# Mixer and routing block: semaphore seeding and wait thresholds for the residual, SiLU and x1-store chains, and moving the zero-fill of the expert slots to the Pool queue with a shared counter

A Trainium2 kernel in raw Bass, reviewed for correctness before it was run.

## The reference

~~~python
import numpy as np
import jax
import jax.numpy as jnp
def _softmax(x, axis=-1):
    return jax.nn.softmax(x, axis=axis)
def _gelu(x):
    return jax.nn.gelu(x, approximate=True)
def _silu(x):
    return jax.nn.silu(x)
def _sigmoid(x):
    return jax.nn.sigmoid(x)
def _layernorm(x, axis=-1, eps=1e-05):
    m = jnp.mean(x, axis=axis, keepdims=True)
    v = jnp.var(x, axis=axis, keepdims=True)
    return (x - m) / jnp.sqrt(v + eps)
def _scatter_add(tgt, idx, src, axis=0):
    return tgt.at[idx].add(src)
def _segment_sum(src, seg, n):
    return jax.ops.segment_sum(src, seg, n)
kernel_name = 'mk_seq_postln_d1_jaxref_r4_009a3d'
def setup_inputs(seed: int=0):
    np.random.seed(seed)
    _w = jnp.asarray
    def _L0_attn_setup():
        import jax, jax.numpy as jnp
        import numpy as np
        DIM = 256
        D_STATE = 16
        D_CONV = 4
        EXPAND = 2
        D_INNER = EXPAND * DIM
        BATCH = 4
        SEQ = 512
        def _reference_tuple_inner(x, in_proj_w, conv_w, x_proj_w, dt_proj_w, dt_proj_b, A_log, D, out_proj_w, norm_w, norm_b):
            Bsz, L, _ = x.shape
            shortcut = x
            mu = jnp.mean(x, axis=-1, keepdims=True)
            var = jnp.var(x, axis=-1, keepdims=True)
            h = (x - mu) / jnp.sqrt(var + 1e-05) * norm_w + norm_b
            h = h @ in_proj_w.T
            hp = jnp.pad(h, ((0, 0), (D_CONV - 1, 0), (0, 0)))
            h_conv = sum((hp[:, k:k + L, :] * conv_w[:, k] for k in range(D_CONV)))
            h = jax.nn.silu(h_conv)
            proj = h @ x_proj_w.T
            dt_in = proj[..., :1]
            B_param = proj[..., 1:1 + D_STATE]
            C_param = proj[..., 1 + D_STATE:]
            dt = jax.nn.softplus(dt_in @ dt_proj_w.T + dt_proj_b)
            A = -jnp.exp(A_log)
            def step(state, inp):
                dt_t, B_t, C_t, x_t = inp
                state = jnp.exp(A[None] * dt_t[:, :, None]) * state + B_t[:, None, :] * x_t[:, :, None]
                y = jnp.einsum('bnd,bd->bn', state, C_t) + D * x_t
                return (state, y)
            init = jnp.zeros((Bsz, D_INNER, D_STATE), x.dtype)
            xs = (jnp.swapaxes(dt, 0, 1), jnp.swapaxes(B_param, 0, 1), jnp.swapaxes(C_param, 0, 1), jnp.swapaxes(h, 0, 1))
            state, ys = jax.lax.scan(step, init, xs)
            y = jnp.swapaxes(ys, 0, 1)
            out = jax.nn.silu(y) @ out_proj_w.T + shortcut
            return (out, state)
        key = jax.random.key(seed)
        ks = jax.random.split(key, 9)
        n = lambda i, shape, scale=0.02: jax.random.normal(ks[i], shape, jnp.float32) * scale
        return {'x': jax.random.normal(ks[0], (BATCH, SEQ, DIM), jnp.float32), 'in_proj_w': n(1, (D_INNER, DIM)), 'conv_w': n(2, (D_INNER, D_CONV), 0.1), 'x_proj_w': n(3, (2 * D_STATE + 1, D_INNER)), 'dt_proj_w': n(4, (D_INNER, 1), 1.0), 'dt_proj_b': n(5, (D_INNER,), 0.1), 'A_log': jax.random.normal(ks[6], (D_INNER, D_STATE), jnp.float32), 'D': jnp.ones((D_INNER,), jnp.float32), 'out_proj_w': n(7, (DIM, D_INNER)), 'norm_w': jnp.ones((DIM,), jnp.float32), 'norm_b': jnp.zeros((DIM,), jnp.float32)}
    _L0_attn_in = _L0_attn_setup()
    def _L0_ffn_setup():
        import jax, jax.numpy as jnp
        import numpy as np
        B, S, D, H, E, K = (4, 512, 256, 1024, 8, 2)
        CAPACITY_FACTOR = 1.5
        C = int(CAPACITY_FACTOR * B * S * K / E)
        key = jax.random.key(seed)
        ks = jax.random.split(key, 6)
        x = jax.random.normal(ks[0], (B, S, D), dtype=jnp.float32)
        w_router = jax.random.normal(ks[1], (D, E), dtype=jnp.float32) * 0.02
        w1 = jax.random.normal(ks[2], (E, D, H), dtype=jnp.float32) * 0.02
        b1 = jnp.zeros((E, H), dtype=jnp.float32)
        w2 = jax.random.normal(ks[3], (E, H, D), dtype=jnp.float32) * 0.02
        b2 = jnp.zeros((E, D), dtype=jnp.float32)
        return {'x': x, 'w_router': w_router, 'w1': w1, 'b1': b1, 'w2': w2, 'b2': b2}
    _L0_ffn_in = _L0_ffn_setup()
    _d = {'L0_attn_x': _L0_attn_in['x'], 'L0_attn_in_proj_w': _L0_attn_in['in_proj_w'], 'L0_attn_conv_w': _L0_attn_in['conv_w'], 'L0_attn_x_proj_w': _L0_attn_in['x_proj_w'], 'L0_attn_dt_proj_w': _L0_attn_in['dt_proj_w'], 'L0_attn_dt_proj_b': _L0_attn_in['dt_proj_b'], 'L0_attn_A_log': _L0_attn_in['A_log'], 'L0_attn_D': _L0_attn_in['D'], 'L0_attn_out_proj_w': _L0_attn_in['out_proj_w'], 'L0_attn_norm_w': _L0_attn_in['norm_w'], 'L0_attn_norm_b': _L0_attn_in['norm_b'], 'L0_ffn_w_router': _L0_ffn_in['w_router'], 'L0_ffn_w1': _L0_ffn_in['w1'], 'L0_ffn_b1': _L0_ffn_in['b1'], 'L0_ffn_w2': _L0_ffn_in['w2'], 'L0_ffn_b2': _L0_ffn_in['b2']}
    _x0 = _d['L0_attn_x']
    _d['L0_attn_x'] = jax.random.normal(jax.random.fold_in(jax.random.key(seed), 1), (1, 4096, 256), dtype=_x0.dtype)
    del _x0
    return _d
def reference(L0_attn_x, L0_attn_in_proj_w, L0_attn_conv_w, L0_attn_x_proj_w, L0_attn_dt_proj_w, L0_attn_dt_proj_b, L0_attn_A_log, L0_attn_D, L0_attn_out_proj_w, L0_attn_norm_w, L0_attn_norm_b, L0_ffn_w_router, L0_ffn_w1, L0_ffn_b1, L0_ffn_w2, L0_ffn_b2):
    def _L0_attn_ref(x, in_proj_w, conv_w, x_proj_w, dt_proj_w, dt_proj_b, A_log, D, out_proj_w, norm_w, norm_b):
        import jax, jax.numpy as jnp
        import numpy as np
        DIM = 256
        D_STATE = 16
        D_CONV = 4
        EXPAND = 2
        D_INNER = EXPAND * DIM
        BATCH = 4
        SEQ = 512
        def _reference_tuple_inner(x, in_proj_w, conv_w, x_proj_w, dt_proj_w, dt_proj_b, A_log, D, out_proj_w, norm_w, norm_b):
            Bsz, L, _ = x.shape
            shortcut = x
            mu = jnp.mean(x, axis=-1, keepdims=True)
            var = jnp.var(x, axis=-1, keepdims=True)
            h = (x - mu) / jnp.sqrt(var + 1e-05) * norm_w + norm_b
            h = h @ in_proj_w.T
            hp = jnp.pad(h, ((0, 0), (D_CONV - 1, 0), (0, 0)))
            h_conv = sum((hp[:, k:k + L, :] * conv_w[:, k] for k in range(D_CONV)))
            h = jax.nn.silu(h_conv)
            proj = h @ x_proj_w.T
            dt_in = proj[..., :1]
            B_param = proj[..., 1:1 + D_STATE]
            C_param = proj[..., 1 + D_STATE:]
            dt = jax.nn.softplus(dt_in @ dt_proj_w.T + dt_proj_b)
            A = -jnp.exp(A_log)
            def step(state, inp):
                dt_t, B_t, C_t, x_t = inp
                state = jnp.exp(A[None] * dt_t[:, :, None]) * state + B_t[:, None, :] * x_t[:, :, None]
                y = jnp.einsum('bnd,bd->bn', state, C_t) + D * x_t
                return (state, y)
            init = jnp.zeros((Bsz, D_INNER, D_STATE), x.dtype)
            xs = (jnp.swapaxes(dt, 0, 1), jnp.swapaxes(B_param, 0, 1), jnp.swapaxes(C_param, 0, 1), jnp.swapaxes(h, 0, 1))
            state, ys = jax.lax.scan(step, init, xs)
            y = jnp.swapaxes(ys, 0, 1)
            out = jax.nn.silu(y) @ out_proj_w.T + shortcut
            return (out, state)
        return _reference_tuple_inner(x, in_proj_w, conv_w, x_proj_w, dt_proj_w, dt_proj_b, A_log, D, out_proj_w, norm_w, norm_b)[0]
    def _L0_ffn_ref(x, w_router, w1, b1, w2, b2):
        import jax, jax.numpy as jnp
        import numpy as np
        B, S, D, H, E, K = (4, 512, 256, 1024, 8, 2)
        CAPACITY_FACTOR = 1.5
        C = int(CAPACITY_FACTOR * B * S * K / E)
        Bs, Ss, Ds = x.shape
        N = Bs * Ss
        xf = x.reshape(N, Ds)
        logits = xf @ w_router
        probs = jax.nn.softmax(logits, axis=-1)
        gate, eidx = jax.lax.top_k(probs, K)
        gate = gate / jnp.sum(gate, axis=-1, keepdims=True)
        oh = jax.nn.one_hot(eidx, E, dtype=jnp.float32)
        ohf = oh.reshape(N * K, E)
        pos = jnp.cumsum(ohf, axis=0) - 1.0
        posk = jnp.sum(pos * ohf, axis=-1).reshape(N, K).astype(jnp.int32)
        keep = posk < C
        gate = gate * keep.astype(gate.dtype)
        e_flat = eidx.reshape(-1)
        p_flat = jnp.where(keep, posk, 0).reshape(-1)
        contrib = (xf[:, None, :] * keep[..., None].astype(xf.dtype)).reshape(N * K, Ds)
        expert_in = jnp.zeros((E, C, Ds), dtype=xf.dtype).at[e_flat, p_flat].add(contrib)
        h = jax.nn.relu(jnp.einsum('ecd,edh->ech', expert_in, w1) + b1[:, None, :])
        expert_out = jnp.einsum('ech,eho->eco', h, w2) + b2[:, None, :]
        tok = expert_out[e_flat, p_flat].reshape(N, K, -1)
        y = jnp.sum(tok * gate[..., None], axis=1)
        return y.reshape(Bs, Ss, -1)
    x = L0_attn_x
    x = _layernorm(x + _L0_attn_ref(x, L0_attn_in_proj_w, L0_attn_conv_w, L0_attn_x_proj_w, L0_attn_dt_proj_w, L0_attn_dt_proj_b, L0_attn_A_log, L0_attn_D, L0_attn_out_proj_w, L0_attn_norm_w, L0_attn_norm_b), axis=-1)
    x = _layernorm(x + _L0_ffn_ref(x, L0_ffn_w_router, L0_ffn_w1, L0_ffn_b1, L0_ffn_w2, L0_ffn_b2), axis=-1)
    return x
_drawn_inputs = setup_inputs
def setup_inputs(seed=0):
    import zlib
    import numpy as np
    out = dict(_drawn_inputs(seed))
    spreads = {'L0_attn_D': (1.0, 0.6),
     'L0_attn_norm_w': (1.0, 0.6),
     'L0_attn_norm_b': (0.0, 0.8),
     'L0_ffn_b1': (0.0, 0.289),
     'L0_ffn_b2': (0.0, 0.1)}
    factors = {'L0_attn_in_proj_w': 6.204,
     'L0_attn_conv_w': 8.0,
     'L0_attn_x_proj_w': 8.0,
     'L0_attn_dt_proj_w': 8.0,
     'L0_attn_dt_proj_b': 8.0,
     'L0_attn_A_log': 8.0,
     'L0_attn_out_proj_w': 6.863}
    for name, (base, spread) in spreads.items():
        noise = np.random.default_rng([zlib.crc32(name.encode()), seed]).standard_normal(out[name].shape)
        drawn = base * np.exp(spread * noise) if base else spread * noise
        out[name] = jnp.asarray(drawn.astype(out[name].dtype))
    for name, factor in factors.items():
        out[name] = (out[name] * factor).astype(out[name].dtype)
    return out
~~~

## The kernel before

This version passed the check below.

Parts that the change does not touch are left out, as marked.

~~~python
from contextlib import ExitStack
import concourse.bass as bass
from concourse import mybir
F32 = mybir.dt.float32
F32R = mybir.dt.float32r
U32 = mybir.dt.uint32
U8 = mybir.dt.uint8
ALU = mybir.AluOpType
ACT = mybir.ActivationFunctionType
AX = mybir.AxisListType
P = 128
L = 4096
D = 256
DI = 512
NS = 16
KC = 4
T = 512
NC = L // T
TJ = T // P
DB = DI // P
KD = D // P
UNITS = NS * DB
E = 8
H = 1024
HB = H // P
TOPK = 2
CAP = int(1.5 * 4 * 512 * TOPK / E)
CT = CAP // P
SLOTS = E * CAP
EPS = 1e-5
ROUTE = 35
N_PARAMS = 13
TINY = 2.0 ** -8
C_ID, C_TRI, C_ONE, C_RANK, C_BASE, C_TRASH, C_END = 0, 128, 256, 384, 416, 480, 544
A_USES = ["xT0", "xT1", "in0", "in1", "in2", "in3", "xp", "dtb"]
Q_USES = ["op0", "op1", "x1T0", "x1T1", "rt", "pos"]
ALL_USES = ["xT0", "xT1", "in0", "in1", "in2", "in3", "op0", "op1", "x1T0", "xp", "x1T1", "dtb", "rt", "pos"]
class Step:
    def __init__(self, c, par, a=True, scan=True, q=True):
        self.c, self.par, self.a, self.scan, self.q = c, par, a, scan, q
        self.uses = [u for u in ALL_USES if (a and u in A_USES) or (q and u in Q_USES)]
        if not q:
            self.base = len(A_USES) * (c + 1)
        else:
            self.base = 2 * len(A_USES) + len(ALL_USES) * (c - 1)
            if not a and not scan:
                self.base = 2 * len(A_USES) + len(ALL_USES) * (NC - 2) + len(Q_USES)
    def before(self, use):
        return self.base + self.uses.index(use)
def steps_of(engine_loop, body):
    body(Step(-1, 1, scan=False, q=False))
    body(Step(0, 0, q=False))
    with engine_loop(1, NC - 2, 2) as c:
        body(Step(c, 1))
        body(Step(c + 1, 0))
    body(Step(NC - 1, (NC - 1) % 2, a=False))
    body(Step(NC, NC % 2, a=False, scan=False))
def wait(eng, sem, value):
    if not isinstance(value, int) or value > 0:
# ... lines 60 to 62 left out
def mixer_and_routing(nc, io, scr, gates, slot_of):
    with ExitStack() as ctx:
        def sb(name, shape, dt=F32):
            return ctx.enter_context(nc.sbuf_tensor(name, shape, dt))
        def ps(name, shape):
            return ctx.enter_context(nc.psum_tensor(name, shape, F32))
        def sem(name):
            return ctx.enter_context(nc.semaphore(name))
# ... lines 71 to 73 left out
        base8 = cst[:, C_BASE:C_BASE + 64].rearrange("p (k e) -> p k e", e=E)
        w_in = sb("w_in", [P, KD, DI])
        w_out = sb("w_out", [P, DB, D])
        w_x = sb("w_x", [P, DB, 2 * NS + 1])
        w_r = sb("w_r", [P, KD, E])
        sel_raw = sb("sel_raw", [2 * NS + 1, (NS + 1) * P])
        sel = sb("sel", [2 * NS + 1, (NS + 1) * P], F32R)
# ... lines 81 to 84 left out
        d_skip = sb("d_skip", [P, DB])
        n_w = sb("n_w", [P, KD])
        n_b = sb("n_b", [P, KD])
        neg_half = sb("neg_half", [P, TJ])
        zeros = sb("zeros", [P, 1024])
        xt = sb("xt", [P, TJ, D])
        st_a = sb("st_a", [P, TJ, 6])
# ... lines 92 to 94 left out
        xn = sb("xn", [P, TJ, D])
        xnT = sb("xnT", [P, KD, T])
        hin = sb("hin", [P, DB, T + KC - 1])
        cv = sb("cv", [P, DB, T])
# ... lines 99 to 114 left out
        st_q = sb("st_q", [P, TJ, 6])
        mv_q = sb("mv_q", [P, TJ, 2])
        ve_q = sb("ve_q", [P, TJ])
        rs_q = sb("rs_q", [P, TJ])
        x1 = sb("x1", [P, TJ, D])
        x1T = sb("x1T", [P, KD, T])
        mx = sb("mx", [P, TJ])
        lg = sb("lg", [P, TJ, E])
# ... lines 123 to 126 left out
        pr2 = sb("pr2", [P, TJ, E])
        pk = sb("pk", [P, TOPK, TJ])
        eq = sb("eq", [P, TJ, E])
        wr = sb("wr", [P, TJ, E])
        wm = sb("wm", [P, TJ])
        oh = sb("oh", [P, TOPK, TJ, E])
        hot = sb("hot", [P, TJ, E])
        hot_sum = sb("hot_sum", [P, E])
        hot_before = sb("hot_before", [P, E])
        po = sb("po", [P, TOPK * TJ, E])
        bo = sb("bo", [P, TOPK * TJ, E])
        pos_k = sb("pos_k", [P, TOPK * TJ])
        base_k = sb("base_k", [P, TOPK * TJ])
        keep = sb("keep", [P, TOPK * TJ])
        den = sb("den", [P, TJ])
        rden = sb("rden", [P, TJ])
        gk = sb("gk", [P, TOPK, TJ])
        kpos = sb("kpos", [P, TOPK * TJ])
        far = sb("far", [P, TOPK * TJ])
        sidx = sb("sidx", [P, TOPK * TJ], U32)
        y_ps = ps("y_ps", [P, DB, T])
        b_ps = ps("b_ps", [P, T])
        u_ps = ps("u_ps", [P, 2, T])
        m_ps = ps("m_ps", [P, T])
        passed = [sem(f"passed_{n}") for n in ("sp", "pool", "dve")]
        params = sem("params")
        setup = sem("setup")
        neg_set = sem("neg_set")
        pool_set = sem("pool_set")
        zeroed = sem("zeroed")
        x_in = sem("x_in")
        xr_in = sem("xr_in")
        c_out = sem("c_out")
        c_in = [sem("c_in0"), sem("c_in1")]
        x1_out = sem("x1_out")
        scattered = sem("scattered")
        filled = sem("filled")
        stat_a = sem("stat_a")
        rstd_a = sem("rstd_a")
        xnT_set = sem("xnT_set")
        hin_set = sem("hin_set")
        conv = sem("conv")
        halo = sem("halo")
        h_set = sem("h_set")
        bc_set = sem("bc_set")
        z_set = sem("z_set")
        soft = sem("soft")
        series = sem("series")
        dt_set = sem("dt_set")
        da_set = sem("da_set")
# ... lines 177 to 182 left out
        y_out = sem("y_out")
        y_silu = sem("y_silu")
        res = sem("res")
        rstd_q = sem("rstd_q")
        x1T_set = sem("x1T_set")
        route = sem("route")
        e_set = sem("e_set")
        block = ctx.enter_context(nc.Block())
        x_dram, expert_in, x1_dram, c_dram = io["x"], scr["expert_in"], scr["x1"], scr["c"]
        def tokens(c):
            return bass.ds(c * T, T)
        @block.sync
        def _(sp):
            for dst, src in ((cst[:, :], io["consts"]), (w_in[:, :, :], io["w_in"].rearrange("(k p) n -> p k n", p=P)),
                             (w_out[:, :, :], io["w_out"].rearrange("(k p) n -> p k n", p=P)),
                             (w_x[:, :, :], io["w_x"].rearrange("(k p) n -> p k n", p=P)),
                             (w_r[:, :, :], io["w_router"].rearrange("(k p) n -> p k n", p=P)),
                             (sel_raw[:, :], io["sel"]),
                             (a_neg[:, :, :], io["a_log"].rearrange("(k p) n -> p k n", p=P)),
                             (conv_w[:, :, :], io["conv_w"].rearrange("(k p) n -> p k n", p=P)),
                             (dt_w[:, :], io["dt_w"]), (dt_b[:, :], io["dt_b"]), (d_skip[:, :], io["d_skip"]),
                             (n_w[:, :], io["n_w"]), (n_b[:, :], io["n_b"])):
                sp.dma_start(dst, src).then_inc(params, 16)
            sp.wait_ge(pool_set, 2)
            rows = SLOTS // P
            slots = expert_in[0:SLOTS, :].rearrange("(p r) d -> p (r d)", r=rows)
            for k in range(rows * D // 1024):
                sp.dma_start(slots[:, k * 1024:(k + 1) * 1024], zeros[:, :]).then_inc(zeroed, 16)
            def c_rows(c, q):
                wait(sp, prod_set, c * UNITS + 16 * (q - 1))
                sp.dma_start(c_row[:, q % 2, :, :], c_dram[4 * q:4 * q + 4, tokens(c)].partition_broadcast(P)
                             ).then_inc(c_in[q % 2], 16)
            def body(s):
                c = s.c
                if s.a:
                    wait(sp, stat_a, 3 * (c + 1))
                    sp.dma_start(xt[:, :, :], x_dram[tokens(c + 1), :].rearrange("(j p) d -> p j d", p=P)
                                 ).then_inc(x_in, 16)
                if s.q:
                    wait(sp, res, 5 * (c - 1))
                    sp.dma_start(xr[:, :, :], x_dram[tokens(c - 1), :].rearrange("(j p) d -> p j d", p=P)
                                 ).then_inc(xr_in, 16)
                if s.scan:
                    c_rows(c, 1)
                    c_rows(c, 2)
                if s.q:
                    sp.wait_ge(res, 5 * c)
                    sp.dma_start(x1_dram[tokens(c - 1), :].rearrange("(j p) d -> p j d", p=P), x1[:, :, :]
                                 ).then_inc(x1_out, 16)
                if s.scan:
                    c_rows(c, 3)
                if s.a:
                    sp.wait_ge(bc_set, 3 * (c + 1) + 1)
                    hold(sp, passed[0])
                    sp.dma_start(c_dram[:, tokens(c + 1)], bcf[NS + 1:2 * NS + 1, :]).then_inc(c_out, 16)
                    sp.wait_ge(c_out, 16 * (c + 2))
                    c_rows(c + 1, 0)
            steps_of(sp.Fori, body)
            sp.wait_ge(zeroed, 16 * (rows * D // 1024))
            sp.wait_ge(x1_out, 16 * NC)
        @block.gpsimd
        def _(pool):
            pool.memset(neg_half[:, :], -0.5).then_inc(pool_set, 1)
            pool.memset(zeros[:, :], 0.0).then_inc(pool_set, 1)
            pool.memset(carry[:, :, :], 0.0).then_inc(pool_set, 1)
            pool.memset(hot_before[:, :], 0.0).then_inc(pool_set, 1)
            pool.memset(hot_sum[:, :], 0.0).then_inc(pool_set, 1)
            pool.memset(hin[:, :, 0:KC - 1], 0.0).then_inc(pool_set, 1)
            def unit(s, u):
                n, db = divmod(u, DB)
                g = s.c * UNITS + u
                if u % 16 == 0:
                    q = n // 4
                    pool.wait_ge(c_in[q % 2], 16 * (2 * s.c + q // 2 + 1))
                pool.wait_ge(scan, g + 1)
                wait(pool, summed, g - 3)
                pool.tensor_tensor(prod[:, u % 4, :], state[:, n % 2, db, :], c_row[:, (n // 4) % 2, n % 4, :],
                                   ALU.mult).then_inc(prod_set, 1)
            def rstd(src, ve, rs, done, ready, need, k):
                pool.wait_ge(ready, need)
                hold(pool, passed[1])
                pool.tensor_scalar(ve[:, :], src[:, :, 1], EPS, None, ALU.add).then_inc(done, 1)
                pool.wait_ge(done, 2 * k + 1)
                pool.tensor_tensor(rs[:, :], ve[:, :], neg_half[:, :], ALU.pow).then_inc(done, 1)
            def softplus_series(s):
                c = s.c
                pool.wait_ge(soft, 3 * (c + 1) + 2)
                wait(pool, dt_set, 3 * (c + 1))
                hold(pool, passed[1])
                pool.tensor_scalar(ser[:, :, :], ez[:, :, :], -0.5, 1.0, ALU.mult, ALU.add).then_inc(series, 1)
                pool.wait_ge(series, 2 * (c + 1) + 1)
                pool.tensor_tensor(ser[:, :, :], ser[:, :, :], ez[:, :, :], ALU.mult).then_inc(series, 1)
            def scatter(s):
                c = s.c
                pool.wait_ge(route, ROUTE * c)
                pool.wait_ge(zeroed, 16 * (SLOTS // P * D // 1024))
                hold(pool, passed[1])
                for k in range(TOPK):
                    for j in range(TJ):
                        col = k * TJ + j
                        pool.indirect_dma_start(expert_in[:, :], bass.IndirectOffsetOnAxis(sidx[:, col:col + 1], 0),
                                                x1[:, j, :], None).then_inc(scattered, 16)
            def body(s):
                for u in range(UNITS if s.scan else 1):
                    if s.scan:
                        unit(s, u)
                    if s.a and (u == 2 or not s.scan):
                        rstd(mv_a, ve_a, rs_a, rstd_a, stat_a, 3 * (s.c + 1) + 2, s.c + 1)
                    if s.q and (u == 33 or not s.scan):
                        rstd(mv_q, ve_q, rs_q, rstd_q, res, 5 * (s.c - 1) + 4, s.c - 1)
                    if s.a and (u == 55 or not s.scan):
                        softplus_series(s)
                    if s.q and (u == UNITS - 1 or not s.scan):
                        scatter(s)
            steps_of(pool.Fori, body)
            pool.wait_ge(scattered, 16 * TOPK * TJ * NC)
        @block.scalar
        def _(act):
            act.wait_ge(params, 16 * N_PARAMS)
            act.activation(a_neg[:, :, :], a_neg[:, :, :], ACT.Exp).then_inc(neg_set, 1)
            act.wait_ge(neg_set, 1)
            act.mul(a_neg[:, :, :], a_neg[:, :, :], -1.0).then_inc(neg_set, 1)
            act.wait_ge(neg_set, 2)
            def unit(s, u):
                n, db = divmod(u, DB)
                g = s.c * UNITS + u
                if u == 0:
                    act.wait_ge(dt_set, 3 * (s.c + 1))
                wait(act, scan, g - 3)
                act.activation(da[:, u % 4, :], dt[s.par][:, db, :], ACT.Exp, scale=a_neg[:, db, n:n + 1]
                               ).then_inc(da_set, 1)
            def take_xT(s, k):
                act.wait_ge(filled, s.before(f"xT{k}") + 1)
                act.activation(xnT[:, k, :], m_ps[:, :], ACT.Identity, scale=n_w[:, k:k + 1], bias=n_b[:, k:k + 1]
                               ).then_inc(xnT_set, 1)
            def take_in(s, db):
                if db == 0:
                    wait(act, halo, s.c + 1)
                    act.wait_ge(pool_set, 6)
                act.wait_ge(filled, s.before(f"in{db}") + 1)
                act.copy(hin[:, db, KC - 1:KC - 1 + T], m_ps[:, :]).then_inc(hin_set, 1)
# ... lines 324 to 337 left out
            def silu_y(s):
                act.wait_ge(y_out, DB * s.c)
                act.activation(yv[:, :, :], yv[:, :, :], ACT.Silu).then_inc(y_silu, 1)
            def take_x1T(s, k):
                act.wait_ge(filled, s.before(f"x1T{k}") + 1)
                act.copy(x1T[:, k, :], m_ps[:, :]).then_inc(x1T_set, 1)
            def exp_logits(s):
                act.wait_ge(route, ROUTE * (s.c - 1) + 2)
                act.activation(ex[:, :, :], lg[:, :, :], ACT.Exp).then_inc(e_set, 1)
            def stages(s, u):
# ... lines 348 to 357 left out
                if s.a and (u == 36 or whole):
                    silu_h(s)
                for k in range(KD):
                    if s.q and (u == 40 + 5 * k or whole):
                        take_x1T(s, k)
                if s.a and (u == 52 or whole):
                    softplus(s)
                if s.q and (u == 53 or whole):
                    exp_logits(s)
            def body(s):
                for u in range(UNITS if s.scan else 1):
                    if s.scan:
                        unit(s, u)
                    stages(s, u)
            steps_of(act.Fori, body)
        @block.vector
        def _(dve):
            dve.wait_ge(params, 16 * N_PARAMS)
            dve.tensor_copy(sel[:, :], sel_raw[:, :]).then_inc(setup, 1)
            dve.wait_ge(pool_set, 6)
            def mult_b(s, u):
                n, db = divmod(u, DB)
                g = s.c * UNITS + u
                if u == 0:
                    dve.wait_ge(h_set, s.c + 1)
                if db == 0:
                    dve.wait_ge(b_set, NS * s.c + n + 1)
                wait(dve, scan, g - 1)
                dve.tensor_tensor(u_ps[:, u % 2, :], h[s.par][:, db, :], b_ps[:, :], ALU.mult).then_inc(u_set, 1)
            def run_scan(s, u):
                n, db = divmod(u, DB)
                g = s.c * UNITS + u
                dve.wait_ge(u_set, g + 1)
                dve.wait_ge(da_set, g + 1)
# ... lines 392 to 419 left out
            def conv_tap(s, db, k):
# ... lines 421 to 423 left out
                if k == 0:
                    dve.wait_ge(hin_set, DB * (c + 1) + db + 1)
                    if db == 0:
                        wait(dve, h_set, c + 1)
                    dve.tensor_scalar(cv[:, db, :], hin[:, db, 0:T], w, None, ALU.mult).then_inc(conv, 1)
                else:
                    dve.wait_ge(conv, m)
# ... lines 431 to 454 left out
            def finish_dt(s):
                c, d = s.c, dt[1 - s.par]
                dve.wait_ge(soft, 3 * (c + 2))
                dve.tensor_scalar(small[:, :, :], ez[:, :, :], TINY, None, ALU.is_lt).then_inc(dt_set, 1)
                dve.wait_ge(dt_set, 3 * (c + 1) + 1)
                dve.wait_ge(series, 2 * (c + 2))
                hold(dve, passed[2])
                dve.copy_predicated(d[:, :, :], small[:, :, :], ser[:, :, :]).then_inc(dt_set, 1)
                dve.wait_ge(dt_set, 3 * (c + 1) + 2)
                dve.scalar_tensor_tensor(out=d[:, :, :].rearrange("p a b -> p (a b)"),
                                         in0=z[:, :, :].rearrange("p a b -> p (a b)"), scalar=0.0,
                                         in1=d[:, :, :].rearrange("p a b -> p (a b)"),
                                         op0=ALU.max, op1=ALU.add).then_inc(dt_set, 1)
            def take_y(s, db):
                dve.wait_ge(summed, s.c * UNITS)
                if db == 0:
                    wait(dve, y_silu, s.c - 1)
                dve.scalar_tensor_tensor(out=yv[:, db, :], in0=h[1 - s.par][:, db, :], scalar=d_skip[:, db:db + 1],
                                         in1=y_ps[:, db, :], op0=ALU.mult, op1=ALU.add).then_inc(y_out, 1)
            def residual(s, half):
                k = 5 * (s.c - 1)
                dve.wait_ge(filled, s.before(f"op{half}") + 1)
                if half == 0:
                    dve.wait_ge(xr_in, 16 * s.c)
                r = xr[:, 2 * half:2 * half + 2, :].rearrange("p a b -> p (a b)")
                dve.scalar_tensor_tensor(out=r, in0=r, scalar=2.0, in1=m_ps[:, :], op0=ALU.mult, op1=ALU.add
                                         ).then_inc(res, 1)
                dve.wait_ge(res, k + half + 1)
            def stats_q(s):
                k = 5 * (s.c - 1)
                for j in range(TJ):
                    i = dve.bn_stats(st_q[:, j, :], xr[:, j, :])
                i.then_inc(res, 1)
                dve.wait_ge(res, k + 3)
                hold(dve, passed[2])
                for j in range(TJ):
                    i = dve.bn_aggr(mv_q[:, j, :], st_q[:, j, :])
                i.then_inc(res, 1)
            def norm_q(s):
                c = s.c
                dve.wait_ge(res, 5 * (c - 1) + 4)
                dve.wait_ge(rstd_q, 2 * c)
                wait(dve, x1_out, 16 * (c - 1))
                wait(dve, scattered, 16 * TOPK * TJ * (c - 1))
                for j in range(TJ):
                    i = dve.tensor_scalar(x1[:, j, :], xr[:, j, :], mv_q[:, j, 0:1], rs_q[:, j:j + 1],
                                          ALU.subtract, ALU.mult)
                i.then_inc(res, 1)
            def over_e(a):
                return a.unsqueeze(2).to_broadcast([P, TJ, E])
            def routing(s, part):
                c = s.c
                n = [{0: 0, 1: 2, 2: 20}[part]]
                r0 = ROUTE * (c - 1)
                def done(i):
                    n[0] += 1
                    i.then_inc(route, 1)
                    dve.wait_ge(route, r0 + n[0])
# ... lines 513 to 517 left out
                if part == 1:
# ... lines 519 to 522 left out
                    src = pr
                    for k in range(TOPK):
                        done(dve.tensor_reduce(pk[:, k, :], src[:, :, :], AX.X, ALU.max))
                        done(dve.tensor_tensor(eq[:, :, :], src[:, :, :], over_e(pk[:, k, :]), ALU.is_equal))
# ... lines 527 to 539 left out
                if part == 2:
# ... lines 541 to 547 left out
                    done(dve.tensor_reduce(base_k[:, :], bo[:, :, :], AX.X, ALU.add))
                    done(dve.tensor_scalar(keep[:, :], pos_k[:, :], float(CAP), None, ALU.is_lt))
                    done(dve.reciprocal(rden[:, :], den[:, :]))
                    done(dve.tensor_tensor(gk[:, :, :], pk[:, :, :],
                                           rden[:, :].unsqueeze(1).to_broadcast([P, TOPK, TJ]), ALU.mult))
                    done(dve.tensor_tensor(gates[:, bass.ds((c - 1) * 8, 8)], gk[:, :, :].rearrange("p k j -> p (k j)"),
                                           keep[:, :], ALU.mult))
# ... lines 555 to 611 left out
        def _(pe):
# ... lines 613 to 617 left out
                wait(pe, u_set, c * UNITS + DB * n)
                pe.matmul(b_ps[:, :], sel[:, (n + 1) * P:(n + 2) * P], bc_hi[par][:, :], start=True, stop=False)
                pe.matmul(b_ps[:, :], sel[:, (n + 1) * P:(n + 2) * P], bc_lo[par][:, :], start=False, stop=True
                          ).then_inc(b_set, 1)
            def add_up(s, u):
                n, db = divmod(u, DB)
                pe.wait_ge(prod_set, s.c * UNITS + u + 1)
                if u < DB:
                    wait(pe, y_out, DB * (s.c - 1) + db + 1)
                pe.matmul(y_ps[:, db, :], ident, prod[:, u % 4, :], start=(n == 0), stop=(n == NS - 1)
                          ).then_inc(summed, 1)
            def read(use, c):
                k = int(use[-1]) if use[-1].isdigit() else 0
                return {"xT": (xnT_set, KD * (c + 1) + k + 1), "in": (hin_set, DB * (c + 1) + k + 1),
                        "op": (res, 5 * (c - 1) + k + 1), "x1T": (x1T_set, KD * (c - 1) + k + 1),
                        "xp": (bc_set, 3 * (c + 1) + 1), "dtb": (z_set, DB * (c + 2)),
                        "rt": (route, ROUTE * (c - 1) + 2), "pos": (route, ROUTE * (c - 1) + 22)
                        }[use.rstrip("0123456789")]
            def take_bank(s, use):
                i = s.uses.index(use)
                if i > 0:
                    pe.wait_ge(*read(s.uses[i - 1], s.c))
                elif use != "xT0":
                    pe.wait_ge(*read("pos", s.c - 1))
            def xT(s, k):
                if k == 0:
                    pe.wait_ge(stat_a, 3 * (s.c + 2))
                take_bank(s, f"xT{k}")
                for j in range(TJ):
                    i = pe.transpose(m_ps[:, j * P:(j + 1) * P], xn[:, j, k * P:(k + 1) * P], ident)
                i.then_inc(filled, 1)
            def in_proj(s, db):
                if db == 0:
                    pe.wait_ge(xnT_set, 2 * (s.c + 2))
                take_bank(s, f"in{db}")
                for k in range(KD):
                    i = pe.matmul(m_ps[:, :], w_in[:, k, db * P:(db + 1) * P], xnT[:, k, :],
                                  start=(k == 0), stop=(k == KD - 1))
                i.then_inc(filled, 1)
            def x_proj(s):
                pe.wait_ge(h_set, s.c + 2)
                take_bank(s, "xp")
                for db in range(DB):
                    i = pe.matmul(m_ps[0:2 * NS + 1, :], w_x[:, db, :], h[1 - s.par][:, db, :],
                                  start=(db == 0), stop=(db == DB - 1))
                i.then_inc(filled, 1)
            def spread_dt(s):
                pe.wait_ge(bc_set, 3 * (s.c + 2))
                take_bank(s, "dtb")
                pe.matmul(m_ps[:, :], sel[:, 0:P], bc_hi[1 - s.par][:, :], start=True, stop=False)
                pe.matmul(m_ps[:, :], sel[:, 0:P], bc_lo[1 - s.par][:, :], start=False, stop=True).then_inc(filled, 1)
            def out_proj(s, half):
                if half == 0:
                    pe.wait_ge(y_silu, s.c)
                take_bank(s, f"op{half}")
                for jj in range(2):
                    j = 2 * half + jj
                    for db in range(DB):
                        i = pe.matmul(m_ps[:, jj * D:(jj + 1) * D], yv[:, db, j * P:(j + 1) * P], w_out[:, db, :],
                                      start=(db == 0), stop=(db == DB - 1))
                i.then_inc(filled, 1)
            def x1_T(s, k):
                if k == 0:
                    pe.wait_ge(res, 5 * s.c)
                take_bank(s, f"x1T{k}")
                for j in range(TJ):
                    i = pe.transpose(m_ps[:, j * P:(j + 1) * P], x1[:, j, k * P:(k + 1) * P], ident)
                i.then_inc(filled, 1)
            def router(s):
                pe.wait_ge(x1T_set, 2 * s.c)
                take_bank(s, "rt")
                for j in range(TJ):
                    for k in range(KD):
                        i = pe.matmul(m_ps[:, j * E:(j + 1) * E], x1T[:, k, j * P:(j + 1) * P], w_r[:, k, :],
                                      start=(k == 0), stop=(k == KD - 1))
                i.then_inc(filled, 1)
            def positions(s):
                pe.wait_ge(route, ROUTE * (s.c - 1) + 20)
# ... lines 696 to 741 left out
def experts(nc, io, scr):
    with ExitStack() as ctx:
        def sb(name, shape, dt=F32):
            return ctx.enter_context(nc.sbuf_tensor(name, shape, dt))
        def sem(name):
            return ctx.enter_context(nc.semaphore(name))
        HALF = CAP // 2
        PASSES = ((0, 0), (0, 1), (1, 0))
        XG = KD * CT // 4
        HG = 2 * HB
        ident = sb("ident2", [P, P])
        b1 = sb("b1", [P, HB, E])
        b2 = sb("b2", [P, E, D])
        rows = [sb(f"rows{i}", [P, CT, D]) for i in range(2)]
        xT = [sb(f"xT_{n}", [P, KD * CAP], F32R) for n in ("hi", "lo")]
        w1_raw = sb("w1_raw", [P, KD, H])
        w2_raw = sb("w2_raw", [P, HB, D])
        w1 = [[sb(f"w1_{n}{i}", [P, KD, H], F32R) for n in ("hi", "lo")] for i in range(2)]
        w2 = [[sb(f"w2_{n}{i}", [P, HB, D], F32R) for n in ("hi", "lo")] for i in range(2)]
        b1_e = sb("b1_e", [P, 2, HB])
# ... lines 762 to 764 left out
        x_ps = ctx.enter_context(nc.psum_tensor("x_ps", [P, 2, 512], F32))
        h_ps = ctx.enter_context(nc.psum_tensor("h_ps", [P, 4, 512], F32))
        o_ps = ctx.enter_context(nc.psum_tensor("o_ps", [P, 2, 512], F32))
# ... lines 768 to 791 left out
        def _(sp):
# ... lines 793 to 795 left out
            def load(e, par):
                wait(sp, x_tr, XG * (e - 1))
                sp.dma_start(rows[par][:, :, :], scr["expert_in"][bass.ds(e * CAP, CAP), :]
                             .rearrange("(j p) d -> p j d", p=P)).then_inc(rows_in[par], 16)
                wait(sp, w_lo, 2 * e)
# ... lines 801 to 894 left out
        def _(pe):
            pe.wait_ge(params, 48)
            def turn(e, par):
                pe.wait_ge(rows_in[par], 8 * (e - par) + 16)
                for g in range(XG):
                    wait(pe, x_lo, XG * e + g - 1)
                    for i in range(4):
                        k, j = divmod(4 * g + i, CT)
                        last = pe.transpose(x_ps[:, (par + g) % 2, i * P:(i + 1) * P], rows[par][:, j, k * P:(k + 1) * P],
                                            ident[:, :])
                    last.then_inc(x_tr, 1)
            def hidden(e, par):
                pe.wait_ge(x_lo, XG * (e + 1))
                pe.wait_ge(w_lo, 2 * e + 1)
                for g in range(HG):
# ... lines 910 to 912 left out
                    for a, b in PASSES:
                        for k in range(KD):
                            c0 = k * CAP + half * HALF
                            last = pe.matmul(h_ps[:, g % 4, 0:HALF], w1[par][a][:, k, hb * P:(hb + 1) * P],
                                             xT[b][:, c0:c0 + HALF], start=(n == 0), stop=(n == 3 * KD - 1))
                            n += 1
                    last.then_inc(h_mm, 1)
# ... lines 920 to 939 left out
def combine(nc, scr, gates, slot_of, out):
    with ExitStack() as ctx:
        def sb(name, shape, dt=F32):
            return ctx.enter_context(nc.sbuf_tensor(name, shape, dt))
        def sem(name):
            return ctx.enter_context(nc.semaphore(name))
        got = sb("got", [P, NC, TOPK, TJ, D])
        x1 = sb("x1_all", [P, NC, TJ, D])
        st = sb("st_f", [P, NC, TJ, 6])
        mv = sb("mv_f", [P, NC, TJ, 2])
        ve = sb("ve_f", [P, NC, TJ])
        sd = sb("sd_f", [P, NC, TJ])
        rs = sb("rs_f", [P, NC, TJ])
        rows_in = [sem(f"got{c}") for c in range(NC)]
        x1_in = [sem(f"x1_in{c}") for c in range(NC)]
        mixed = sem("mixed")
        rooted = sem("rooted")
# ... lines 957 to 960 left out
        def _(pool):
            for c in range(NC):
                for k in range(TOPK):
                    for j in range(TJ):
                        col = (c * TOPK + k) * TJ + j
                        pool.indirect_dma_start(got[:, c, k, j, :], None, scr["expert_out"],
                                                bass.IndirectOffsetOnAxis(slot_of[:, col:col + 1], 0)
                                                ).then_inc(rows_in[c], 16)
        @block.sync
        def _(sp):
            for c in range(NC):
                sp.dma_start(x1[:, c, :, :], scr["x1"][c * T:(c + 1) * T, :].rearrange("(j p) d -> p j d", p=P)
                             ).then_inc(x1_in[c], 16)
            with sp.Fori(0, NC) as c:
                sp.wait_ge(normed, 2 * c + 2)
                sp.dma_start(out[bass.ds(c * T, T), :].rearrange("(j p) d -> p j d", p=P),
                             x1[:, bass.ds(c, 1), :, :].rearrange("p o j d -> p (o j) d")).then_inc(stored, 16)
            sp.wait_ge(stored, 16 * NC)
        @block.scalar
        def _(act):
            with act.Fori(0, NC) as c:
                act.wait_ge(mixed, 5 * c + 5)
                act.activation(sd[:, bass.ds(c, 1), :], ve[:, bass.ds(c, 1), :], ACT.Sqrt).then_inc(rooted, 1)
        @block.vector
        def _(dve):
            def mix(c):
                dve.wait_ge(rows_in[c], 16 * TOPK * TJ)
                dve.wait_ge(x1_in[c], 16)
                for k in range(TOPK):
                    for j in range(TJ):
                        col = (c * TOPK + k) * TJ + j
                        i = dve.scalar_tensor_tensor(out=x1[:, c, j, :], in0=got[:, c, k, j, :],
                                                     scalar=gates[:, col:col + 1], in1=x1[:, c, j, :],
                                                     op0=ALU.mult, op1=ALU.add)
                    i.then_inc(mixed, 1)
                    dve.wait_ge(mixed, 5 * c + k + 1)
                for j in range(TJ):
                    i = dve.bn_stats(st[:, c, j, :], x1[:, c, j, :])
                i.then_inc(mixed, 1)
                dve.wait_ge(mixed, 5 * c + 3)
# ... lines 1001 to 1003 left out
                dve.wait_ge(mixed, 5 * c + 4)
                dve.tensor_scalar(ve[:, c, :], mv[:, c, :, 1], EPS, None, ALU.add).then_inc(mixed, 1)
            def norm(c):
                dve.wait_ge(rooted, c + 1)
                dve.reciprocal(rs[:, c, :], sd[:, c, :]).then_inc(normed, 1)
                dve.wait_ge(normed, 2 * c + 1)
                for j in range(TJ):
                    i = dve.tensor_scalar(x1[:, c, j, :], x1[:, c, j, :], mv[:, c, j, 0:1], rs[:, c, j:j + 1],
                                          ALU.subtract, ALU.mult)
                i.then_inc(normed, 1)
            for c in range(NC):
                mix(c)
                if c > 0:
                    norm(c - 1)
            norm(NC - 1)
def program(nc, io, out):
    scr = {
        "expert_in": nc.dram_tensor("expert_in", (SLOTS + TOPK * L, D), F32, kind="Internal").ap(),
        "expert_out": nc.dram_tensor("expert_out", (SLOTS, D), F32, kind="Internal").ap(),
        "x1": nc.dram_tensor("x1_scratch", (L, D), F32, kind="Internal").ap(),
        "c": nc.dram_tensor("c_scratch", (NS, L), F32, kind="Internal").ap(),
    }
    cols = TOPK * L // P
    with nc.sbuf_tensor("gates", [P, cols], F32) as gates, nc.sbuf_tensor("slot_of", [P, cols], U32) as slot_of:
        mixer_and_routing(nc, io, scr, gates, slot_of)
        experts(nc, io, scr)
        combine(nc, scr, gates, slot_of, out)
def constants():
    import numpy as np
    c = np.zeros((P, C_END), np.float32)
    c[:, C_ID:C_ID + P] = np.eye(P)
    c[:, C_TRI:C_TRI + P] = np.triu(np.ones((P, P)), 1)
    c[:, C_ONE:C_ONE + P] = 1
    c[:, C_RANK:C_RANK + TJ * E] = np.tile(E - np.arange(E), TJ)
    c[:, C_BASE:C_BASE + TOPK * TJ * E] = np.tile(CAP * np.arange(E), TOPK * TJ)
    for ch in range(NC):
        for k in range(TOPK):
            for j in range(TJ):
                t = ch * T + j * P + np.arange(P)
                c[:, C_TRASH + (ch * TOPK + k) * TJ + j] = SLOTS + TOPK * t + k
    sel = np.zeros((2 * NS + 1, NS + 1, P), np.float32)
    for n in range(NS + 1):
        sel[n, n, :] = 1
    return c, sel.reshape(2 * NS + 1, (NS + 1) * P)
def kernel(**inputs):
# ... lines 1049 to 1064 left out
    io = {k[3:]: nc.dram_tensor(k, v.shape, mybir.dt.from_np(v.dtype), kind="ExternalInput").ap()
          for k, v in arrays.items()}
    out = nc.dram_tensor("out", (L, D), F32, kind="ExternalOutput").ap()
# ... lines 1068 to 1071 left out
~~~

## The change

Every wait inside the dynamic loop gets a threshold of at least one, so the first trip no longer waits for zero. `res`, `y_silu` and `x1_out` are seeded once with `sem_inc(..., 1)`, and each of their thresholds moves up by one. The zero-fill of `expert_in` moves from the SP queue to the Pool queue and shares the semaphore `slotted` with the row scatters, so one counter covers both and its base is `16 * ZEROS`.

~~~diff
--- before.py
+++ after.py
@@ -28,8 +28,9 @@
 CT = CAP // P
 SLOTS = E * CAP
 EPS = 1e-5
 ROUTE = 35
+ZEROS = SLOTS * D // (P * 1024)
 N_PARAMS = 13
 TINY = 2.0 ** -8
 C_ID, C_TRI, C_ONE, C_RANK, C_BASE, C_TRASH, C_END = 0, 128, 256, 384, 416, 480, 544
 A_USES = ["xT0", "xT1", "in0", "in1", "in2", "in3", "xp", "dtb"]
@@ -152,15 +153,14 @@
         params = sem("params")
         setup = sem("setup")
         neg_set = sem("neg_set")
         pool_set = sem("pool_set")
-        zeroed = sem("zeroed")
         x_in = sem("x_in")
         xr_in = sem("xr_in")
         c_out = sem("c_out")
         c_in = [sem("c_in0"), sem("c_in1")]
         x1_out = sem("x1_out")
-        scattered = sem("scattered")
+        slotted = sem("slotted")
         filled = sem("filled")
         stat_a = sem("stat_a")
         rstd_a = sem("rstd_a")
         xnT_set = sem("xnT_set")
@@ -202,13 +202,9 @@
                              (conv_w[:, :, :], io["conv_w"].rearrange("(k p) n -> p k n", p=P)),
                              (dt_w[:, :], io["dt_w"]), (dt_b[:, :], io["dt_b"]), (d_skip[:, :], io["d_skip"]),
                              (n_w[:, :], io["n_w"]), (n_b[:, :], io["n_b"])):
                 sp.dma_start(dst, src).then_inc(params, 16)
-            sp.wait_ge(pool_set, 2)
-            rows = SLOTS // P
-            slots = expert_in[0:SLOTS, :].rearrange("(p r) d -> p (r d)", r=rows)
-            for k in range(rows * D // 1024):
-                sp.dma_start(slots[:, k * 1024:(k + 1) * 1024], zeros[:, :]).then_inc(zeroed, 16)
+            sp.sem_inc(x1_out, 1)
             def c_rows(c, q):
                 wait(sp, prod_set, c * UNITS + 16 * (q - 1))
                 sp.dma_start(c_row[:, q % 2, :, :], c_dram[4 * q:4 * q + 4, tokens(c)].partition_broadcast(P)
                              ).then_inc(c_in[q % 2], 16)
@@ -218,16 +214,16 @@
                     wait(sp, stat_a, 3 * (c + 1))
                     sp.dma_start(xt[:, :, :], x_dram[tokens(c + 1), :].rearrange("(j p) d -> p j d", p=P)
                                  ).then_inc(x_in, 16)
                 if s.q:
-                    wait(sp, res, 5 * (c - 1))
+                    sp.wait_ge(res, 1 + 5 * (c - 1))
                     sp.dma_start(xr[:, :, :], x_dram[tokens(c - 1), :].rearrange("(j p) d -> p j d", p=P)
                                  ).then_inc(xr_in, 16)
                 if s.scan:
                     c_rows(c, 1)
                     c_rows(c, 2)
                 if s.q:
-                    sp.wait_ge(res, 5 * c)
+                    sp.wait_ge(res, 1 + 5 * c)
                     sp.dma_start(x1_dram[tokens(c - 1), :].rearrange("(j p) d -> p j d", p=P), x1[:, :, :]
                                  ).then_inc(x1_out, 16)
                 if s.scan:
                     c_rows(c, 3)
@@ -237,18 +233,21 @@
                     sp.dma_start(c_dram[:, tokens(c + 1)], bcf[NS + 1:2 * NS + 1, :]).then_inc(c_out, 16)
                     sp.wait_ge(c_out, 16 * (c + 2))
                     c_rows(c + 1, 0)
             steps_of(sp.Fori, body)
-            sp.wait_ge(zeroed, 16 * (rows * D // 1024))
-            sp.wait_ge(x1_out, 16 * NC)
+            sp.wait_ge(x1_out, 1 + 16 * NC)
         @block.gpsimd
         def _(pool):
             pool.memset(neg_half[:, :], -0.5).then_inc(pool_set, 1)
             pool.memset(zeros[:, :], 0.0).then_inc(pool_set, 1)
             pool.memset(carry[:, :, :], 0.0).then_inc(pool_set, 1)
             pool.memset(hot_before[:, :], 0.0).then_inc(pool_set, 1)
             pool.memset(hot_sum[:, :], 0.0).then_inc(pool_set, 1)
             pool.memset(hin[:, :, 0:KC - 1], 0.0).then_inc(pool_set, 1)
+            pool.wait_ge(pool_set, 2)
+            slots = expert_in[0:SLOTS, :].rearrange("(p r) d -> p (r d)", p=P)
+            for k in range(ZEROS):
+                pool.dma_start(slots[:, k * 1024:(k + 1) * 1024], zeros[:, :]).then_inc(slotted, 16)
             def unit(s, u):
                 n, db = divmod(u, DB)
                 g = s.c * UNITS + u
                 if u % 16 == 0:
@@ -274,36 +273,37 @@
                 pool.tensor_tensor(ser[:, :, :], ser[:, :, :], ez[:, :, :], ALU.mult).then_inc(series, 1)
             def scatter(s):
                 c = s.c
                 pool.wait_ge(route, ROUTE * c)
-                pool.wait_ge(zeroed, 16 * (SLOTS // P * D // 1024))
+                pool.wait_ge(slotted, 16 * ZEROS)
                 hold(pool, passed[1])
                 for k in range(TOPK):
                     for j in range(TJ):
                         col = k * TJ + j
                         pool.indirect_dma_start(expert_in[:, :], bass.IndirectOffsetOnAxis(sidx[:, col:col + 1], 0),
-                                                x1[:, j, :], None).then_inc(scattered, 16)
+                                                x1[:, j, :], None).then_inc(slotted, 16)
             def body(s):
                 for u in range(UNITS if s.scan else 1):
                     if s.scan:
                         unit(s, u)
                     if s.a and (u == 2 or not s.scan):
                         rstd(mv_a, ve_a, rs_a, rstd_a, stat_a, 3 * (s.c + 1) + 2, s.c + 1)
                     if s.q and (u == 33 or not s.scan):
-                        rstd(mv_q, ve_q, rs_q, rstd_q, res, 5 * (s.c - 1) + 4, s.c - 1)
+                        rstd(mv_q, ve_q, rs_q, rstd_q, res, 1 + 5 * (s.c - 1) + 4, s.c - 1)
                     if s.a and (u == 55 or not s.scan):
                         softplus_series(s)
                     if s.q and (u == UNITS - 1 or not s.scan):
                         scatter(s)
             steps_of(pool.Fori, body)
-            pool.wait_ge(scattered, 16 * TOPK * TJ * NC)
+            pool.wait_ge(slotted, 16 * (ZEROS + TOPK * TJ * NC))
         @block.scalar
         def _(act):
             act.wait_ge(params, 16 * N_PARAMS)
             act.activation(a_neg[:, :, :], a_neg[:, :, :], ACT.Exp).then_inc(neg_set, 1)
             act.wait_ge(neg_set, 1)
             act.mul(a_neg[:, :, :], a_neg[:, :, :], -1.0).then_inc(neg_set, 1)
             act.wait_ge(neg_set, 2)
+            act.sem_inc(y_silu, 1)
             def unit(s, u):
                 n, db = divmod(u, DB)
                 g = s.c * UNITS + u
                 if u == 0:
@@ -373,8 +373,9 @@
         @block.vector
         def _(dve):
             dve.wait_ge(params, 16 * N_PARAMS)
             dve.tensor_copy(sel[:, :], sel_raw[:, :]).then_inc(setup, 1)
+            dve.sem_inc(res, 1)
             dve.wait_ge(pool_set, 6)
             def mult_b(s, u):
                 n, db = divmod(u, DB)
                 g = s.c * UNITS + u
@@ -467,22 +468,22 @@
                                          op0=ALU.max, op1=ALU.add).then_inc(dt_set, 1)
             def take_y(s, db):
                 dve.wait_ge(summed, s.c * UNITS)
                 if db == 0:
-                    wait(dve, y_silu, s.c - 1)
+                    wait(dve, y_silu, s.c)
                 dve.scalar_tensor_tensor(out=yv[:, db, :], in0=h[1 - s.par][:, db, :], scalar=d_skip[:, db:db + 1],
                                          in1=y_ps[:, db, :], op0=ALU.mult, op1=ALU.add).then_inc(y_out, 1)
             def residual(s, half):
-                k = 5 * (s.c - 1)
+                k = 1 + 5 * (s.c - 1)
                 dve.wait_ge(filled, s.before(f"op{half}") + 1)
                 if half == 0:
                     dve.wait_ge(xr_in, 16 * s.c)
                 r = xr[:, 2 * half:2 * half + 2, :].rearrange("p a b -> p (a b)")
                 dve.scalar_tensor_tensor(out=r, in0=r, scalar=2.0, in1=m_ps[:, :], op0=ALU.mult, op1=ALU.add
                                          ).then_inc(res, 1)
                 dve.wait_ge(res, k + half + 1)
             def stats_q(s):
-                k = 5 * (s.c - 1)
+                k = 1 + 5 * (s.c - 1)
                 for j in range(TJ):
                     i = dve.bn_stats(st_q[:, j, :], xr[:, j, :])
                 i.then_inc(res, 1)
                 dve.wait_ge(res, k + 3)
@@ -491,12 +492,12 @@
                     i = dve.bn_aggr(mv_q[:, j, :], st_q[:, j, :])
                 i.then_inc(res, 1)
             def norm_q(s):
                 c = s.c
-                dve.wait_ge(res, 5 * (c - 1) + 4)
+                dve.wait_ge(res, 1 + 5 * (c - 1) + 4)
                 dve.wait_ge(rstd_q, 2 * c)
-                wait(dve, x1_out, 16 * (c - 1))
-                wait(dve, scattered, 16 * TOPK * TJ * (c - 1))
+                dve.wait_ge(x1_out, 1 + 16 * (c - 1))
+                dve.wait_ge(slotted, 16 * (ZEROS + TOPK * TJ * (c - 1)))
                 for j in range(TJ):
                     i = dve.tensor_scalar(x1[:, j, :], xr[:, j, :], mv_q[:, j, 0:1], rs_q[:, j:j + 1],
                                           ALU.subtract, ALU.mult)
                 i.then_inc(res, 1)
@@ -628,9 +629,9 @@
                           ).then_inc(summed, 1)
             def read(use, c):
                 k = int(use[-1]) if use[-1].isdigit() else 0
                 return {"xT": (xnT_set, KD * (c + 1) + k + 1), "in": (hin_set, DB * (c + 1) + k + 1),
-                        "op": (res, 5 * (c - 1) + k + 1), "x1T": (x1T_set, KD * (c - 1) + k + 1),
+                        "op": (res, 1 + 5 * (c - 1) + k + 1), "x1T": (x1T_set, KD * (c - 1) + k + 1),
                         "xp": (bc_set, 3 * (c + 1) + 1), "dtb": (z_set, DB * (c + 2)),
                         "rt": (route, ROUTE * (c - 1) + 2), "pos": (route, ROUTE * (c - 1) + 22)
                         }[use.rstrip("0123456789")]
             def take_bank(s, use):
@@ -667,9 +668,9 @@
                 pe.matmul(m_ps[:, :], sel[:, 0:P], bc_hi[1 - s.par][:, :], start=True, stop=False)
                 pe.matmul(m_ps[:, :], sel[:, 0:P], bc_lo[1 - s.par][:, :], start=False, stop=True).then_inc(filled, 1)
             def out_proj(s, half):
                 if half == 0:
-                    pe.wait_ge(y_silu, s.c)
+                    pe.wait_ge(y_silu, 1 + s.c)
                 take_bank(s, f"op{half}")
                 for jj in range(2):
                     j = 2 * half + jj
                     for db in range(DB):
@@ -677,9 +678,9 @@
                                       start=(db == 0), stop=(db == DB - 1))
                 i.then_inc(filled, 1)
             def x1_T(s, k):
                 if k == 0:
-                    pe.wait_ge(res, 5 * s.c)
+                    pe.wait_ge(res, 1 + 5 * s.c)
                 take_bank(s, f"x1T{k}")
                 for j in range(TJ):
                     i = pe.transpose(m_ps[:, j * P:(j + 1) * P], x1[:, j, k * P:(k + 1) * P], ident)
                 i.then_inc(filled, 1)
~~~

## The check

The check is the build for the chip, then a run in the instruction-level simulator with its race detector on. The run must end, and the outputs must be finite and agree with the reference within bounds. The ways it can end:

A. it passes
B. a data race: two accesses to the same memory (SBUF, PSUM or DRAM) that nothing orders, a PSUM bank conflict among them
C. a semaphore race: a wait that different increments can meet, or an increment or clear that is not ordered with a wait and can change what the wait sees
D. deadlock or hang: instructions wait on each other for ever, whether the build finds the cycle, the simulator stops, or the run times out
E. NaN or inf turns up in an output or on the way
F. wrong values: finite, but they differ from the reference by more than the check allows
G. a read of memory that was never written or still holds another tile's data, or an access out of bounds
H. the build refuses the kernel: no space, an operand or instruction that the hardware rules do not allow, or a check of the builder such as low-precision accumulation
I. the chip stops the program with an error

## The review, before the run

**`slotted` (least obvious count).** CAP = 768, so SLOTS = 6144. `ZEROS = SLOTS * D // (P * 1024)` is 12, equal to the old `rows * D // 1024` = 48·256/1024. The Pool issues 12 fills (192), then 8 scatters per chunk (128 each).
- The first scatter waits `slotted >= 16 * ZEROS`. Only the fills have been issued by then, so 192 needs all twelve, whatever order they finish in.
- In `norm_q`, DVE waits 192 at c=1 and 320 at c=2. Scatter(c) is issued only after `route >= ROUTE * c`, which DVE reaches after `norm_q(c)`. No scatter of the same chunk can fill the count early.
- The Pool's repeated wait for 192 at c≥2 is already satisfied. The earlier scatters have also landed, because `norm_q(c)` waited for them.
- The final wait is 16·(12 + 64) = 1216, equal to the total issued.

**Zero-fill data.** `pool.wait_ge(pool_set, 2)` covers the second memset, the one on `zeros`. Increments from one engine arrive in order here, where all of them are on Pool's memsets, and the SP used the same threshold before. The view `"(p r) d -> p (r d)"` with p=P gives the same [128, 12288] layout, and twelve slices of 1024 cover it. Source and destination are both F32. Fills and scatters to `expert_in` are ordered by the Pool's own wait.

**`res`.** The DVE seed makes it 1, and each chunk adds two residuals, stats, aggr and norm, so it ends at 1+5c.
- SP load of `xr`: `1 + 5 * (c - 1)`, after the previous norm. At c=1 only the seed can meet it, since `residual` needs `xr_in`, which follows that wait.
- `residual` waits k+1 and k+2, and `stats_q` waits k+3, with k = 1+5(c-1).
- Pool `rstd` and `norm_q` both wait 1+5(c-1)+4.
- The x1 store and `x1_T` wait 1+5c.
- `read("op")` gives 1+5(c-1)+k+1.

All visible users moved together.

**`y_silu`.** It is seeded to 1, so after chunk c it holds 1+c. `take_y` waits `s.c`, which is the previous SiLU. `out_proj` waits `1 + s.c`. `silu_y(c)` needs `y_out >= DB * s.c`, which follows `take_y(c)`, so the seed and the first SiLU cannot stand in for each other.

**`x1_out` (least trust).** The SP sequencer adds 1, then SP's own DMAs add 16 each. DVE waits 1, 17, 33 and so on, and the end waits 129. Store c is issued after `res >= 1 + 5 * c`, hence after DVE's wait in `norm_q(c)`, so one store at most is outstanding and no partial count can pass. The Trainium skill's page "DMA: Bandwidth & Descriptors" advises that a DMA's semaphore be dedicated, start at zero and be waited for in multiples of 16. This use departs from that advice. By arithmetic it is sound, because a threshold of 1+16n needs the seed and all n full completions. What remains is a builder rule against mixing the two kinds of increment, and nothing shown states one.

**Deadlock.** The seeds depend only on `params` (DVE, and ACT through `neg_set`) or on nothing (SP). The parameter loads are issued before SP first waits for `res`. The Pool's fills depend only on its memsets. No new cycle appears.

**Trips.** Steps -1 and 0 have q false, so none of the changed per-chunk waits run there. The loop covers c = 1 to 6, then 7 and 8 follow. `s.before` already used an integer plus a loop expression, so `1 + 5 * (c - 1)` should lower.

**Buffers.** `x1` is rewritten only after its store and scatters finish. `xr` is reloaded only after its norm. `zeros` has no writer in the shown code after its memset. PSUM use does not change.

**Numerics.** There is no arithmetic change; only queues and thresholds differ.

**Unseen lines.** A stale threshold on `res` or `y_silu` in the omitted stages is possible but unlikely, since all the helpers that use them are shown.

A 0.81, B 0.03, C 0.06, D 0.03, E 0.01, F 0.01, G 0.01, H 0.03, I 0.01

Forecast: A

## The result

The version passed the check.

## Why

The change passes because each raised threshold moved together with its seed, and each wait on a shared counter asks for everything issued so far, except the Pool's repeated wait in `scatter` from step 2 on, which is already met and guards nothing new.

**`slotted`.** The Pool issues twelve fills, 12·16 = 192. In `scatter`, `pool.wait_ge(slotted, 16 * ZEROS)` also asks for 192. When the first scatter reaches it nothing else has been issued, so it means all twelve fills have landed.

In `norm_q` DVE waits `16 * (ZEROS + TOPK * TJ * (c - 1))`, which is 192, 320, 448 and so on. The eight scatters of step c cannot add to that total early. They wait for `route >= ROUTE * c`, and those increments come from DVE after `norm_q` of the same step. Each wait therefore equals the total issued so far, and the closing wait is 16·(12 + 64) = 1216.

Had the DVE wait kept its old base, `16 * TOPK * TJ * (c - 1)`, step 2 would have asked for 128. The fills alone meet that, so `x1` could be rewritten while scatters still read it.

**Fill source.** The fills read `zeros`, which the second Pool memset writes. `pool.wait_ge(pool_set, 2)` stands between them. Without that line, nothing that the race detector counts would order the fill DMAs after the memset.

**`y_silu`.** The seed makes the value 1 + c after the SiLU of step c. `take_y` waits for `s.c`, the previous step's SiLU, and `out_proj` waits for `1 + s.c`, this step's. Had `out_proj` kept `s.c`, the seed would have met its first wait, and at step 8, which has no scan units to hold PE back, the matmul could have read `yv` before the SiLU.

**`res`.** DVE makes the seed and all five increments of a step. The `xr` load waits `1 + 5 * (c - 1)`. The bank release in `read`, the x1 store, `x1_T`, `rstd` and DVE's own waits all carry the same extra one. Had `x1_T` kept `5 * s.c`, the seed plus two residuals, `bn_stats` and `bn_aggr` would be enough for it at step 1, and at step 8, which has no scan units to hold PE back, the transpose could have read `x1` before `norm_q` wrote it.

**`x1_out`.** Two kinds of increment meet here: 1 from the SP sequencer and 16 from each store. DVE asks for 1, 17, 33 and so on. The store of step c follows `sp.wait_ge(res, 1 + 5 * c)`, and that value needs `norm_q(c)`, which comes after DVE's wait. At most one store is therefore open at a time. A threshold of 1 + 16n needs the seed and n complete stores; the final value is 129.

**No new cycle.** The Pool's fills depend only on its memsets. The DVE and ACT seeds follow the parameter loads, which SP issues before its first wait on `res`. `norm_q(1)` now also waits for the fills, which are issued before the Pool's loop.

The pass shows that the build and the race detector accept the seeds and the shared counter. It does not show that any of these changes was needed, since the earlier version passed too, nor does it show any gain in speed. The slips above are derived from the code and were not run.

## On a chip

The Trainium skill's page "DMA: Bandwidth & Descriptors" gives as a rule that a DMA semaphore is dedicated, must be 0 at first DMA use and is waited for in multiples of 16. `x1_out` departs from that rule, since it now starts at 1 and is waited for at 1 + 16n; the arithmetic in the code is sound, but nothing shown runs it on a chip. The same page says that DMAs issued from GpSimd have their descriptors generated in software there, so the timing of the twelve fills on a chip is also open.

## The review in hindsight

The forecast was right. What decided it was counting each semaphore over the steps and asking, for every wait, which increments could already have been issued. For `slotted` this gave the key line: "No scatter of the same chunk can fill the count early." For `x1_out` it gave "one store at most is outstanding and no partial count can pass".

The review gave least trust to the mixed increments of 1 and 16 on `x1_out` and left a builder rule as the remaining doubt. The pass settles that for the build and the simulator.

"Increments from one engine arrive in order" was asserted for `pool_set` without its reason. The conclusion holds: each Pool core works through its instructions in order, so all eight cannot have finished a later memset before the second, and a count of 2 means the first two. It is a gap in the argument and changes nothing in the verdict.

## What to carry to other kernels

When a counter is given a seed or a new base, list every wait on it, those inside lookup tables and other engines' helpers included, and check that each moved by the same amount; a threshold left behind can be met one event too early. A seed on a semaphore that DMAs increment also departs from the rule given under On a chip. When several DMAs share a semaphore, check at each wait that the threshold equals everything that can have been issued by then, or that any DMA it leaves out is issued only once the counted ones have landed, because, as the Trainium skill's page "DMA: Bandwidth & Descriptors" explains, a later DMA's early increments can otherwise fill the count. When a transfer moves to another queue, check that the new issuer waits for whatever writes its source.
